# A change to a kernel

A Trainium2 kernel in Tile for eight cores. Each change is traced through the code before it is run; then its result is given, and at the end why.

## The inputs

From the reference program:

~~~python
kernel_name = 'mk_adj_seq_d1_adj_r2_a7f8b7'
~~~

The reference program's inputs, by name, type and shape, before any split over the cores:

~~~text
x: bfloat16 [8, 1024, 256]
adj: bfloat16 [8, 1024, 1024]
L0_gnn_Wq: bfloat16 [256, 256]
L0_gnn_bq: bfloat16 [256]
L0_gnn_Wk: bfloat16 [256, 256]
L0_gnn_bk: bfloat16 [256]
L0_gnn_Wv: bfloat16 [256, 256]
L0_gnn_bv: bfloat16 [256]
L0_gnn_Wo: bfloat16 [256, 256]
L0_gnn_bo: bfloat16 [256]
L0_gnn_gamma: bfloat16 [256]
L0_gnn_beta: bfloat16 [256]
~~~

## The kernel

This version passes the check below.

~~~python
import math
import concourse.bass as bass
from concourse import mybir
from concourse.libnrt import ArmIdentity, PhysicalAddress, get_dma_mask_from_physical
from concourse.masks import make_identity
BF = mybir.dt.bfloat16
F32 = mybir.dt.float32
AF = mybir.ActivationFunctionType
OP = mybir.AluOpType
N, D, H, DK = 1024, 256, 8, 32
NT = N // 128
CH = [(0, 2), (2, 2), (4, 2), (6, 1), (7, 1)]
SCALE = 1.0 / math.sqrt(DK)
SAFE, DOWN = 28.0, 2.0**-54
LOGICAL = [ArmIdentity(k, n=128).logical for k in range(128)]
def input_shard_spec():
    b = ("core_a", "core_b", "hbm")
    return {"x": (b, None, None), "adj": (b, None, None)}
def kernel(tc, ins, outs):
    nc = tc.nc
    x, adj, out = ins["x"][:, :, :], ins["adj"][:, :, :], outs[0][:, :, :]
    W = {k: ins["L0_gnn_W" + k][:, :] for k in "qkvo"}
    B = {k: ins["L0_gnn_b" + k][:] for k in "qkvo"}
    with (
        tc.tile_pool(name="const", bufs=1) as cp,
        tc.tile_pool(name="work", bufs=7) as wp,
        tc.tile_pool(name="small", bufs=4) as sp,
        tc.tile_pool(name="ps_s", bufs=3, space=bass.MemoryType.PSUM) as ps_s,
        tc.tile_pool(name="ps_o", bufs=1, space=bass.MemoryType.PSUM) as ps_o,
        tc.tile_pool(name="ps_m", bufs=1, space=bass.MemoryType.PSUM) as ps_m,
    ):
        ident = cp.tile([128, 128], BF, name="ident")
        make_identity(nc, ident[:])
        xr = x[0].rearrange("(p t) d -> p t d", t=NT)
        ar = adj[0].rearrange("(p t) k -> p t k", t=NT)
        xs = [cp.tile([128, 2, D], BF, name=f"xs{i}") for i in range(4)]
        wn = {k: cp.tile([128, 2, D], BF, name=f"wn_{k}") for k in "qkvo"}
        adjn = cp.tile([128, NT, N], BF, name="adjn")
        bqk = cp.tile([4, 128], BF, name="bqk")
        bv2 = cp.tile([2, 128], BF, name="bv2")
        bo = cp.tile([1, D], BF, name="bo")
        gb = cp.tile([128, 2, D], BF, name="gb")
        def load_x(eng, i):
            eng.dma_start(xs[i][:], xr[:, 2 * i : 2 * i + 2, :])
        def load_w(eng, k):
            eng.dma_start(wn[k][:], W[k].rearrange("(a p) d -> p a d", p=128))
        def load_adj(eng, c):
            t0, nt = CH[c]
            eng.dma_start(adjn[:, t0 : t0 + nt, :], ar[:, t0 : t0 + nt, :])
        load_x(nc.sync, 0)
        nc.scalar.dma_start(wn["k"][:, 0, :], W["k"][0:128, :])
        nc.sync.dma_start(wn["q"][:, 0, :], W["q"][0:128, :])
        nc.sync.dma_start(bqk[0:2, :], B["q"].rearrange("(g p) -> g p", p=128))
        nc.scalar.dma_start(bqk[2:4, :], B["k"].rearrange("(g p) -> g p", p=128))
        load_x(nc.sync, 1)
        load_x(nc.sync, 2)
        load_x(nc.sync, 3)
        load_w(nc.sync, "v")
        load_adj(nc.sync, 0)
        nc.sync.dma_start(wn["k"][:, 1, :], W["k"][128:256, :])
        nc.sync.dma_start(wn["q"][:, 1, :], W["q"][128:256, :])
        load_adj(nc.sync, 1)
        load_w(nc.sync, "o")
        nc.sync.dma_start(bv2[:], B["v"].rearrange("(g p) -> g p", p=128))
        nc.sync.dma_start(bo[:], B["o"].unsqueeze(0))
        nc.sync.dma_start(gb[:, 0, :], ins["L0_gnn_gamma"][:].unsqueeze(0).to_broadcast([128, D]))
        nc.sync.dma_start(gb[:, 1, :], ins["L0_gnn_beta"][:].unsqueeze(0).to_broadcast([128, D]))
        for c in range(2, len(CH)):
            load_adj(nc.sync, c)
        one = cp.tile([128, 128], BF, name="one")
        nc.vector.memset(one[:], 1.0)
        mhalf = cp.tile([128, 2], F32, name="mhalf")
        nc.vector.memset(mhalf[:], -0.5)
        heads = cp.tile([128, 4], BF, name="heads")
        nc.vector.memset(heads[:], 0.0)
        for h in range(4):
            nc.vector.memset(heads[h * DK : (h + 1) * DK, h : h + 1], 1.0)
        heads_f = cp.tile([128, 4], F32, name="heads_f")
        nc.vector.tensor_copy(heads_f[:], heads[:])
        warm = sp.tile([128, 1], F32, name="warm")
        nc.scalar.activation(warm[:], mhalf[:, 0:1], AF.Exp)
        wT = {k: cp.tile([128, 2, D], BF, name=f"wT_{k}") for k in "qkvo"}
        xT = cp.tile([128, 2, N], BF, name="xT")
        qT = cp.tile([128, 2, N], BF, name="qT")
        kT = cp.tile([128, 2, N], BF, name="kT")
        v_sb = cp.tile([128, NT, H, DK + 1], BF, name="v_sb")
        nc.vector.memset(v_sb[:, :, :, DK : DK + 1], 1.0)
        adjT = [cp.tile([128, NT, nt, 128], BF, name=f"adjT{c}") for c, (_, nt) in enumerate(CH)]
        bT = cp.tile([128, 4], F32, name="bT")
        bvT = cp.tile([128, 2], BF, name="bvT")
        brow = cp.tile([128, D], BF, name="brow")
        nc.gpsimd.memset(brow[:], 0.0)
        row0 = cp.tile([128, 128], BF, name="row0")
        nc.gpsimd.memset(row0[:], 0.0)
        nc.gpsimd.memset(row0[0:1, :], 1.0)
        onat = [cp.tile([128, 2, nt, 2, 128], BF, name=f"onat{c}") for c, (_, nt) in enumerate(CH)]
        oT = [cp.tile([128, 2, nt * 128], BF, name=f"oT{c}") for c, (_, nt) in enumerate(CH)]
        sq = cp.tile([128, 2, N], BF, name="sq")
        mx = cp.tile([128, 2], BF, name="mx")
        safe = cp.tile([1, 1], mybir.dt.int32, name="safe")
        ysb = [cp.tile([128, nt, D], BF, name=f"ysb{c}") for c, (_, nt) in enumerate(CH)]
        SETS = [[range(1, 8)] if c < len(CH) - 3 else [range(1, 4), range(4, 8)] for c in range(len(CH))]
        recv = [
            [cp.tile([128, len(rs), nt * D], BF, name=f"recv{c}_{i}") for i, rs in enumerate(SETS[c])]
            for c, (_, nt) in enumerate(CH)
        ]
        outv = out.rearrange("r (p t) d -> p r t d", t=NT)
        ET = mybir.EngineType
        ENGS = [ET.PE, ET.DVE, ET.Activation, ET.Pool, ET.SP]
        S_, V_ = nc.scalar, nc.vector
        LAST = len(CH) - 1
        fins = {}
        def ps(pool, shape, dt):
            if pool == "s":
                return ps_s.tile(shape, dt, name="s_ps", tag="s")
            if pool == "o":
                return ps_o.tile(shape, dt, name="o_ps", tag="o")
            return ps_m.tile(shape, dt, name="m_ps", tag="m")
        def evict(eng, dst, src, bias=None):
            if eng is nc.scalar:
                if bias is None:
                    nc.scalar.copy(dst, src)
                else:
                    nc.scalar.activation(dst, src, AF.Identity, bias=bias)
            elif bias is None:
                nc.vector.tensor_copy(dst, src)
            else:
                nc.vector.tensor_scalar(dst, src, bias, None, op0=OP.add)
        def w_mm(pt, k, gs):
            for a in range(2):
                for n, g in enumerate(gs):
                    nc.tensor.transpose(
                        pt[:, a, n * 128 : (n + 1) * 128], wn[k][:, g, a * 128 : (a + 1) * 128], ident[:]
                    )
        def x_mm(pt, i):
            for a in range(2):
                for j in range(2):
                    nc.tensor.transpose(
                        pt[:, a, j * 128 : (j + 1) * 128], xs[i][:, j, a * 128 : (a + 1) * 128], ident[:]
                    )
        def proj_mm(pp, k, g, i):
            for a in range(2):
                nc.tensor.matmul(
                    pp, wT[k][:, a, g * 128 : (g + 1) * 128], xT[:, a, i * 256 : (i + 1) * 256], start=(a == 0), stop=(a == 1)
                )
        def w_step(k, pool="m"):
            pt = ps(pool, [128, 2, 256], BF)
            w_mm(pt, k, [0, 1])
            return lambda: evict(V_, wT[k][:], pt[:])
        def wkq1_step():
            pt = ps("m", [128, 2, 2, 128], BF)
            w_mm(pt[:, 0], "k", [1])
            w_mm(pt[:, 1], "q", [1])
            def ev():
                evict(V_, wT["k"][:, :, 128:256], pt[:, 0])
                evict(V_, wT["q"][:, :, 128:256], pt[:, 1])
            return ev
        def p_step(k, g, pairs, pool="m", eng=V_):
            pp = ps(pool, [128, len(pairs) * 256], F32)
            for n, i in enumerate(pairs):
                proj_mm(pp[:, n * 256 : (n + 1) * 256], k, g, i)
            dst = (kT if k == "k" else qT)[:, g, pairs[0] * 256 : (pairs[-1] + 1) * 256]
            col = (2 if k == "k" else 0) + g
            return lambda: evict(eng, dst, pp[:], bias=bT[:, col : col + 1])
        def q1_step():
            pp = ps("m", [128, 2, 256], F32)
            for g in range(2):
                proj_mm(pp[:, g, :], "q", g, 1)
            def ev():
                for g in range(2):
                    evict(V_, qT[:, g, 256:512], pp[:, g, :], bias=bT[:, g : g + 1])
            return ev
        def v_step(i, pool="m"):
            pp = ps(pool, [128, 2, D], F32)
            for j in range(2):
                for a in range(2):
                    nc.tensor.matmul(
                        pp[:, j, :], xT[:, a, (2 * i + j) * 128 : (2 * i + j + 1) * 128], wT["v"][:, a, :],
                        start=(a == 0), stop=(a == 1),
                    )
            return lambda: evict(
                V_, v_sb[:, 2 * i : 2 * i + 2, :, 0:DK], pp[:].rearrange("p t (h d) -> p t h d", h=H)
            )
        def bvT_step(pool="m"):
            pt = ps(pool, [128, 2], BF)
            nc.tensor.transpose(pt[:], bv2[:], ident[0:2, 0:2])
            return lambda: nc.vector.tensor_copy(bvT[:], pt[:])
        def brow_step():
            pb = ps("m", [1, D], F32)
            for a in range(2):
                nc.tensor.matmul(pb[:], bvT[:, a : a + 1], wT["o"][:, a, :], start=(a == 0), stop=False)
            nc.tensor.matmul(pb[:], one[0:1, 0:1], bo[:], start=False, stop=True)
            return lambda: evict(V_, brow[0:1, :], pb[:])
        def adj_step(c, hf, pool="m"):
            nt = CH[c][1]
            nj = 8 // nt
            pt = ps(pool, [128, nj, nt, 128], BF)
            t0 = CH[c][0]
            src = adjn[:, t0 : t0 + nt, :].rearrange("p t (k j) -> p t j k", j=NT)
            for j in range(nj):
                for t in range(nt):
                    nc.tensor.transpose(pt[:, j, t, :], src[:, t, hf * nj + j, :], ident[:])
            return lambda: nc.vector.tensor_scalar(
                adjT[c][:, hf * nj : hf * nj + nj, :, :], pt[:], 1e-8, DOWN, op0=OP.max, op1=OP.mult
            )
        def o_step(c, gs, pool="m", eng=V_):
            nt = CH[c][1]
            pt = ps(pool, [128, len(gs), nt, 128], BF)
            for n, g in enumerate(gs):
                for t in range(nt):
                    nc.tensor.transpose(pt[:, n, t, :], onat[c][:, bass.ds(ok[0], 1), t, g, :].squeeze(1), ident[:])
            return lambda: evict(
                eng, oT[c][:, gs[0] : gs[-1] + 1, :], pt[:].rearrange("p g t q -> p g (t q)")
            )
        ok = [None]
        def sq_step(k, g):
            src = qT if k == "q" else kT
            nc.vector.tensor_tensor(sq[:, g, :], src[:, g, :], src[:, g, :], op=OP.mult)
        def norm_step(k):
            pn = ps("m", [128, 2, NT, 4], F32)
            for g in range(2):
                for t in range(NT):
                    nc.tensor.matmul(
                        pn[:, g, t, :], sq[:, g, t * 128 : (t + 1) * 128], heads[:], start=True, stop=True
                    )
            j = "qk".index(k)
            return lambda: nc.vector.tensor_reduce(
                mx[:, j : j + 1], pn[:].rearrange("p g t h -> p (g t h)"), axis=mybir.AxisListType.X, op=OP.max
            )
        def flag_step():
            pf = ps("m", [1, 2, 128], F32)
            for j in range(2):
                nc.tensor.matmul(pf[:, j, :], mx[:, j : j + 1], ident[:], start=True, stop=True)
            def ev():
                m2 = sp.tile([1, 2], F32, name="m2")
                nc.vector.tensor_reduce(m2[:], pf[:], axis=mybir.AxisListType.X, op=OP.max)
                pr = sp.tile([1, 1], F32, name="pr")
                nc.vector.tensor_tensor(pr[:], m2[:, 0:1], m2[:, 1:2], op=OP.mult)
                nc.vector.tensor_scalar(safe[:], pr[:], (SAFE / SCALE) ** 2, None, op0=OP.is_le)
            return ev
        def guarded():
            ok[0] = nc.values_load(safe[0:1, 0:1], engines=ENGS, min_val=0, max_val=1,
                                   skip_runtime_bounds_check_because="is_le gives 0 or 1")
            with tc.If(ok[0] == 0):
                true_max()
        def true_max():
            la = cp.tile([128, N], F32, name="la")
            lg = cp.tile([128, N], F32, name="lg")
            qh = cp.tile([128, 128], BF, name="qh")
            pq = cp.tile([128, NT, 128], BF, name="pq")
            pqT = cp.tile([128, NT, 128], BF, name="pqT")
            st = cp.tile([128, 4], F32, name="sm")
            res = cp.tile([128, NT, D], BF, name="res")
            with tc.For_i(0, NT, 1) as t:
                nc.vector.tensor_scalar(
                    la[:].rearrange("p (j k) -> p j k", j=NT),
                    adjn[:, bass.ds(t, 1), :].squeeze(1).rearrange("p (k j) -> p j k", j=NT),
                    1e-8, None, op0=OP.max,
                )
                nc.scalar.activation(la[:], la[:], AF.Ln)
                with tc.For_i(0, 2, 1) as g, tc.For_i(0, 4, 1) as r:
                    nc.vector.tensor_scalar(
                        qh[:], qT[:, bass.ds(g, 1), bass.ds(t * 128, 128)].squeeze(1), heads_f[:, bass.ds(r, 1)], None,
                        op0=OP.mult,
                    )
                    for hf in range(2):
                        sc = ps("m", [128, 512], F32)
                        nc.tensor.matmul(
                            sc[:], qh[:], kT[:, bass.ds(g, 1), hf * 512 : (hf + 1) * 512].squeeze(1), start=True, stop=True
                        )
                        nc.vector.scalar_tensor_tensor(
                            lg[:, hf * 512 : (hf + 1) * 512], sc[:], SCALE, la[:, hf * 512 : (hf + 1) * 512],
                            op0=OP.mult, op1=OP.add,
                        )
                    nc.vector.tensor_reduce(st[:, 0:1], lg[:], axis=mybir.AxisListType.X, op=OP.max)
                    nc.vector.tensor_scalar(st[:, 1:2], st[:, 0:1], -1.0, None, op0=OP.mult)
                    nc.scalar.activation(
                        pq[:].rearrange("p j k -> p (j k)"), lg[:], AF.Exp, bias=st[:, 1:2], accum_out=st[:, 2:3]
                    )
                    nc.vector.reciprocal(st[:, 3:4], st[:, 2:3])
                    pt = ps("m", [128, NT, 128], BF)
                    for j in range(NT):
                        nc.tensor.transpose(pt[:, j, :], pq[:, j, :], ident[:])
                    nc.vector.tensor_copy(pqT[:], pt[:])
                    po = ps("m", [128, DK], F32)
                    for j in range(NT):
                        nc.tensor.matmul(
                            po[:], pqT[:, j, :], v_sb[:, j, bass.ds(g * 4 + r, 1), 0:DK].squeeze(1),
                            start=(j == 0), stop=(j == NT - 1),
                        )
                    nc.vector.tensor_scalar(
                        res[:, bass.ds(t, 1), bass.ds((g * 4 + r) * DK, DK)].squeeze(1), po[:], st[:, 3:4], None,
                        op0=OP.mult,
                    )
            for c, (t0, nt) in enumerate(CH):
                nc.vector.tensor_copy(
                    onat[c][:, 0].rearrange("p t g d -> p t (g d)"), res[:, t0 : t0 + nt, :]
                )
            nc.scalar.activation(st[:, 0:1], st[:, 1:2], AF.Exp)
        pys = {}
        def y_res(c, pool="m"):
            t0, nt = CH[c]
            py = pys[c] = ps(pool, [128, nt, D], F32)
            for t in range(nt):
                tt = t0 + t
                nc.tensor.matmul(py[:, t, :], ident[:], xs[tt // 2][:, tt % 2, :], start=(t == 0), stop=False,
                                 skip_group_check=True)
                nc.tensor.matmul(py[:, t, :], row0[:], brow[:], start=False, stop=False, skip_group_check=True)
        def y_proj(c, gs):
            nt = CH[c][1]
            for t in range(nt):
                for g in gs:
                    nc.tensor.matmul(
                        pys[c][:, t, :], oT[c][:, g, t * 128 : (t + 1) * 128], wT["o"][:, g, :],
                        start=False, stop=(g == 1), skip_group_check=True,
                    )
        lns, pows = {}, {}
        def ln_a(c):
            nt = CH[c][1]
            st = sp.tile([128, nt, 6], F32, name="st")
            lns[c] = st
            for t in range(nt):
                nc.vector.bn_stats(st[:, t, :], pys[c][:, t, :])
        def ln_b(c):
            nt = CH[c][1]
            py, st = pys[c], lns[c]
            mv = sp.tile([128, nt, 2], F32, name="mv")
            rs = sp.tile([128, nt], F32, name="rs")
            z = sp.tile([128, nt, D], F32, name="z", bufs=2)
            for t in range(nt):
                nc.vector.bn_aggr(mv[:, t, :], st[:, t, :])
            nc.vector.tensor_scalar(rs[:], mv[:, :, 1], 1e-5, None, op0=OP.add)
            pows[c] = lambda: nc.gpsimd.tensor_tensor(rs[:], rs[:], mhalf[:, 0:nt], op=OP.pow)
            for t in range(nt):
                nc.vector.scalar_tensor_tensor(
                    z[:, t, :], py[:, t, :], mv[:, t, 0:1], gb[:, 0, :], op0=OP.subtract, op1=OP.mult
                )
            def fin():
                for t in range(nt):
                    nc.vector.scalar_tensor_tensor(
                        ysb[c][:, t, :], z[:, t, :], rs[:, t : t + 1], gb[:, 1, :], op0=OP.mult, op1=OP.add
                    )
            fins[c] = fin
        def ln_act(c):
            py = pys[c][:, 0, :]
            nm = sp.tile([128, 1], F32, name="nm")
            ss = sp.tile([128, 1], F32, name="ss")
            rs = sp.tile([128, 1], F32, name="rs1")
            z = sp.tile([128, D], F32, name="z1", bufs=1)
            junk = [sp.tile([128, D], F32, name=f"junk{i}", bufs=1) for i in range(2)]
            nc.scalar.activation(junk[0][:], py, AF.Identity, scale=-1.0 / D, accum_out=nm[:])
            nc.scalar.activation(junk[1][:], py, AF.Square, bias=nm[:], accum_out=ss[:])
            nc.gpsimd.tensor_scalar(rs[:], ss[:], 1.0 / D, 1e-5, op0=OP.mult, op1=OP.add)
            nc.gpsimd.tensor_tensor(rs[:], rs[:], mhalf[:, 0:1], op=OP.pow)
            def fin():
                nc.vector.scalar_tensor_tensor(z[:], py, nm[:], gb[:, 0, :], op0=OP.add, op1=OP.mult)
                nc.vector.scalar_tensor_tensor(ysb[c][:, 0, :], z[:], rs[:], gb[:, 1, :], op0=OP.mult, op1=OP.add)
            fins[c] = fin
        with tc.collective(
            replica_groups=[list(range(8))], shared_outs=[r[:] for rc in recv for r in rc], sems=sum(map(len, SETS))
        ) as cc:
            def exchange(c):
                t0, nt = CH[c]
                for arm in tc.SwitchCoreId([mybir.EngineType.Pool, mybir.EngineType.SP], n=128):
                    me = arm.logical % 8
                    base = int(arm) // 8 * 8
                    zero = next(PhysicalAddress.from_phys(k) for k in range(base, base + 8) if LOGICAL[k] % 8 == 0)
                    sem0 = sum(len(rs) for rs in SETS[:c])
                    if me:
                        i = next(i for i, rs in enumerate(SETS[c]) if me in rs)
                        cc.remote_dma(
                            recv[c][i][:, me - SETS[c][i][0], :],
                            ysb[c][:].rearrange("p t d -> p (t d)"),
                            remote_sem=cc.sems[sem0 + i],
                            pid=zero.pnc,
                            routing_id=zero.rid,
                            dma_engine_mask=get_dma_mask_from_physical(arm.pa.phys, zero.phys),
                        )
                    else:
                        if c == 0:
                            cc.wait_entry_barrier(synchronizes=[recv[0][0][:]])
                        nc.sync.dma_start(outv[:, 0, t0 : t0 + nt, :], ysb[c][:])
                        for i, rs in enumerate(SETS[c]):
                            total = sum(
                                bin(get_dma_mask_from_physical(k, zero.phys)).count("1")
                                for k in range(base, base + 8)
                                if LOGICAL[k] % 8 in rs
                            )
                            cc.wait_inc(cc.sems[sem0 + i], total, acquire=[recv[c][i][:]])
                            nc.sync.dma_start(
                                outv[:, rs[0] : rs[-1] + 1, t0 : t0 + nt, :],
                                recv[c][i][:].rearrange("p r (t d) -> p r t d", t=nt),
                            )
            bats = []
            for c, (t0, nt) in enumerate(CH):
                for g in range(2):
                    nb = 2 * nt
                    bats += [(c, g, i, nb) for i in range(nb)]
            n = len(bats)
            sps, pes, pms, ops = {}, {}, {}, {}
            fill = [None]
            def score(b):
                c, g, i, nb = bats[b]
                t0, nt = CH[c]
                nk = NT // nb
                s = [ps("s", [128, 2, nk, nt * 128], F32) for _ in range(2)]
                for k2 in range(nk):
                    kt = i * nk + k2
                    for h in range(4):
                        r = h * DK
                        nc.tensor.matmul(
                            s[h // 2][:, h % 2, k2, :],
                            kT[r : r + DK, g, kt * 128 : (kt + 1) * 128],
                            qT[r : r + DK, g, t0 * 128 : (t0 + nt) * 128],
                            start=True,
                            stop=True,
                        )
                sps[b] = s
            def soft(b):
                pes[b] = wp.tile([128, 4, 512], BF, name="pe")
                s = sps.pop(b)
                for lo, hi in [(0, 2), (2, 4)] if b < n - 1 else [(0, 2), (2, 3), (3, 4)]:
                    pr = lo // 2
                    nc.scalar.activation(
                        pes[b][:, lo:hi, :],
                        s[pr][:, lo - 2 * pr : hi - 2 * pr].rearrange("p h k q -> p h (k q)"),
                        AF.Exp,
                        scale=SCALE,
                    )
            def mask(b, eng, lo, hi):
                c, g, i, nb = bats[b]
                nt = CH[c][1]
                nk = NT // nb
                if b not in pms:
                    pms[b] = wp.tile([128, 4, nk, nt * 128], BF, name="pm", bufs=10)
                eng.tensor_tensor(
                    pms[b][:, lo:hi].rearrange("p h k q -> p h (k q)"),
                    pes[b][:, lo:hi, :],
                    adjT[c][:, i * nk : (i + 1) * nk, :, :]
                    .rearrange("p k t q -> p (k t q)")
                    .unsqueeze(1)
                    .to_broadcast([128, hi - lo, 512]),
                    op=OP.mult,
                )
            def pv(b, pool="o", keep=0):
                c, g, i, nb = bats[b]
                nt = CH[c][1]
                nk = NT // nb
                if i == 0:
                    full = ps(pool, [128, 512], F32)
                    ops[c, g] = full[:, 0 : nt * 4 * (DK + 1)].rearrange("p (t h d) -> p t h d", t=nt, h=4)
                    fill[0] = full
                o, pm = ops[c, g], pms[b]
                def hold():
                    for _ in range(keep):
                        nc.tensor.matmul(
                            fill[0][:, 384:512], ident[:], ident[:], start=False, stop=False, skip_group_check=True
                        )
                if i == nb - 1:
                    hold()
                for h in range(4):
                    for k2 in range(nk):
                        kt = i * nk + k2
                        for t in range(nt):
                            nc.tensor.matmul(
                                o[:, t, h, :],
                                pm[:, h, k2, t * 128 : (t + 1) * 128],
                                v_sb[:, kt, g * 4 + h, :],
                                start=(i == 0 and k2 == 0 and h == 0 and t == 0),
                                stop=(i == nb - 1 and k2 == nk - 1 and h == 3 and t == nt - 1),
                                skip_group_check=True,
                            )
                if i < nb - 1:
                    hold()
            def norm(b):
                c, g, i, nb = bats[b]
                nt = CH[c][1]
                if i == nb - 1:
                    o = ops[c, g]
                    rc = sp.tile([128, nt, 4, 1], F32, name="rc")
                    nc.vector.reciprocal(rc[:], o[:, :, :, DK : DK + 1])
                    nc.vector.tensor_tensor(
                        onat[c][:, 1, :, g, :].rearrange("p t (h d) -> p t h d", h=4),
                        o[:, :, :, 0:DK],
                        rc[:].to_broadcast([128, nt, 4, DK]),
                        op=OP.mult,
                    )
            with tc.manual_schedule(engines={ET.PE, ET.DVE, ET.Activation, ET.Pool}):
                wu = ps("m", [128, 512], F32)
                for _ in range(19):
                    nc.tensor.matmul(wu[:, 0:128], one[:], one[:], start=True, stop=True)
                x0 = ps("s", [128, 2, 256], BF)
                x_mm(x0, 0)
                evict(V_, xT[:, :, 0:256], x0[:])
                wk0 = ps("s", [128, 2, 128], BF)
                w_mm(wk0, "k", [0])
                evict(S_, wT["k"][:, :, 0:128], wk0[:])
                wq0 = ps("s", [128, 2, 128], BF)
                w_mm(wq0, "q", [0])
                evict(V_, wT["q"][:, :, 0:128], wq0[:])
                bp = ps("m", [128, 4], BF)
                nc.tensor.transpose(bp[:], bqk[:], ident[0:4, 0:4])
                nc.vector.tensor_copy(bT[:], bp[:])
                kp = ps("s", [128, 256], F32)
                proj_mm(kp[:], "k", 0, 0)
                qp = ps("s", [128, 256], F32)
                proj_mm(qp[:], "q", 0, 0)
                evict(V_, kT[:, 0, 0:256], kp[:], bias=bT[:, 2:3])
                evict(S_, qT[:, 0, 0:256], qp[:], bias=bT[:, 0:1])
                x1 = ps("o", [128, 2, 256], BF)
                x_mm(x1, 1)
                evict(V_, xT[:, :, 256:512], x1[:])
                score(0)
                p_step("k", 0, [1])()
                x2 = ps("o", [128, 2, 512], BF)
                x_mm(x2[:, :, 0:256], 2)
                x_mm(x2[:, :, 256:512], 3)
                evict(V_, xT[:, :, 512:1024], x2[:])
                A, C, D1, D2, D3, X = {}, {}, {}, {}, {}, {}
                def put(d, w, f):
                    d.setdefault(w, []).append(f)
                def step2(w, f, first=False):
                    put(C, w, lambda: D1.setdefault(w + 1, []).insert(0 if first else len(D1.get(w + 1, [])), f()))
                put(A, 0, lambda: p_step("k", 0, [2, 3], "o"))
                put(C, 0, lambda: adj_step(0, 0))
                put(A, 1, wkq1_step)
                put(C, 1, lambda: adj_step(0, 1, "o"))
                put(A, 2, lambda: p_step("k", 1, [0, 1]))
                put(A, 2, lambda: p_step("q", 1, [0], "o"))
                step2(3, lambda: p_step("k", 1, [2, 3], "o"))
                put(A, 3, lambda: w_step("v"))
                step2(3, lambda: v_step(0))
                step2(4, lambda: v_step(1, "o"))
                step2(5, q1_step)
                step2(5, lambda: v_step(2, "o"))
                step2(6, lambda: adj_step(1, 0))
                step2(6, lambda: v_step(3, "o"))
                step2(7, lambda: adj_step(1, 1))
                step2(4, lambda: w_step("o"))
                step2(7, lambda: bvT_step("o"), first=True)
                step2(8, brow_step)
                put(D2, 8, lambda: sq_step("k", 0))
                step2(9, lambda: p_step("q", 0, [2, 3]))
                put(D2, 9, lambda: sq_step("k", 1))
                step2(10, lambda: p_step("q", 1, [2, 3]))
                step2(11, lambda: norm_step("k"))
                step2(12, lambda: adj_step(2, 0))
                put(D2, 12, lambda: sq_step("q", 0))
                step2(13, lambda: adj_step(2, 1))
                put(D2, 13, lambda: sq_step("q", 1))
                step2(14, lambda: norm_step("q"))
                put(C, 15, flag_step)
                put(A, 16, lambda: adj_step(3, 0))
                GUARD = 17
                put(C, 17, lambda: adj_step(4, 0))
                for c, w in ((0, 18), (1, 22), (2, 26)):
                    put(A, w, lambda c=c: o_step(c, [0, 1]))
                    if c < 1:
                        w += 1
                        put(C, w, lambda c=c: y_res(c))
                    else:
                        put(A, w + 1, lambda c=c: y_res(c))
                    put(C, w + 1, lambda c=c: y_proj(c, [0, 1]))
                    put(D1, w + 2, lambda c=c: ln_a(c))
                    put(D2, w + 2, lambda c=c: ln_b(c))
                    put(X, w + 2, lambda c=c: pows[c]())
                    put(D2 if c == 2 else D3, w + 3 if c < 2 else 30, lambda c=c: fins[c]())
                    if c < 2:
                        put(X, w + 4, lambda c=c: exchange(c))
                put(A, 30, lambda: late(o_step(3, [0, 1])))
                put(C, 31, lambda: y_res(3, "s"))
                put(C, 31, lambda: y_res(4))
                put(X, 30, lambda: exchange(2))
                def late(e):
                    put(D2, 30, e)
                PV, nxt = {}, 0
                for w in range(8, n):
                    k = 2 if w in (8, 11, 14, 15, 21, 25) else 1
                    PV[w] = [b for b in range(nxt, nxt + k) if b <= w - 2]
                    nxt += len(PV[w])
                assert nxt == n - 2
                KEEP = {11: 4, 13: 2, 14: 3, 16: 6, 17: 6, 18: 3, 19: 3, 21: 2, 24: 5, 25: 2, 26: 3, 28: 7, 29: 4, 30: 5}
                p, l = LAST - 1, LAST
                def dmask(b):
                    if b < n - 1:
                        mask(b, nc.vector, 2 if pool2(b) else 1, 4)
                    else:
                        mask(b, nc.vector, 0, 2)
                        mask(b, nc.vector, 2, 3)
                        mask(b, nc.vector, 3, 4)
                def pool2(b):
                    return b < 5 or b == n - 2 or b < n - 3 and (b % 2 == 0 or b > n - 6)
                for w in range(n):
                    soft(w)
                    if w + 1 < n:
                        score(w + 1)
                    if w == GUARD:
                        guarded()
                    evs = [fn() for fn in A.get(w, [])]
                    for fn in D1.get(w, []):
                        fn()
                    for e in evs:
                        if e:
                            e()
                    if w:
                        dmask(w - 1)
                    pvs = PV.get(w, [])
                    for b in pvs[:1]:
                        pv(b, keep=KEEP.get(w, 0))
                        if b < n - 3:
                            norm(b)
                    for fn in D2.get(w, []):
                        fn()
                    for fn in C.get(w, []):
                        e = fn()
                        if e:
                            e()
                    for b in pvs[1:]:
                        pv(b)
                        norm(b)
                    for fn in D3.get(w, []):
                        fn()
                    if w < n - 1:
                        mask(w, nc.gpsimd, 0, 2 if pool2(w) else 1)
                    for fn in X.get(w, []):
                        fn()
                y_proj(p, [0, 1])
                ln_act(p)
                pv(n - 2, "s")
                dmask(n - 1)
                norm(n - 3)
                pv(n - 1)
                o_step(l, [0], "s", S_)()
                norm(n - 1)
                e = o_step(l, [1], "s", S_)
                y_proj(l, [0])
                e()
                fins[p]()
                exchange(p)
                y_proj(l, [1])
                ln_a(l)
                ln_b(l)
                pows[l]()
                fins[l]()
                exchange(l)
~~~

## The check

Each version is built for the chip and then run in the instruction-level simulator with its race detector on. The run must end, and the outputs must be finite and agree with the reference within bounds. A version can fail by a data race, a semaphore race, a deadlock, NaN or inf, wrong values, a read of memory that it has not written, or a refusal by the build. The simulator fills memory that was never written with NaN and refuses most reads of bytes that still belong to an earlier tile. Tile gives a tile its slot at its first write; tiles of one tag take their slots in the order in which the code first writes them, while other ready work may be reordered; a deadlock over slots is found when the kernel is built. The race detector takes semaphore waits and drains, with what follows from them, as order. Queue order serves between TensorE's matmuls and transposes, except in the row-tile case below; on another engine it does not order a compute instruction's write after an earlier compute instruction's read, whatever the distance. It also counts as data races, when nothing orders them, two engines on one PSUM bank and 32-partition quadrant, reads included; two matmuls from different row tiles of one tiling mode into one bank and quadrant; and two Pool instructions in which different Q7 cores both read or both write the same 16 partitions, the cores being counted from each operand's start partition. A wait on an engine's compute instruction covers its earlier compute instructions. Most reads of SBUF or PSUM bytes last written under another tensor's name are refused, padding included.

## Change 1, to the kernel above

~~~diff
--- before.py
+++ after.py
@@ -162,6 +162,16 @@
             dst = (kT if k == "k" else qT)[:, g, pairs[0] * 256 : (pairs[-1] + 1) * 256]
             col = (2 if k == "k" else 0) + g
             return lambda: evict(eng, dst, pp[:], bias=bT[:, col : col + 1])
+        def kq1_step():
+            pk, pq = ps("m", [128, 2, 256], F32), ps("o", [128, 256], F32)
+            proj_mm(pk[:, 0, :], "k", 1, 0)
+            proj_mm(pq[:], "q", 1, 0)
+            proj_mm(pk[:, 1, :], "k", 1, 1)
+            def ev():
+                evict(V_, kT[:, 1, 0:256], pk[:, 0, :], bias=bT[:, 3:4])
+                evict(V_, qT[:, 1, 0:256], pq[:], bias=bT[:, 1:2])
+                evict(V_, kT[:, 1, 256:512], pk[:, 1, :], bias=bT[:, 3:4])
+            return ev
         def q1_step():
             pp = ps("m", [128, 2, 256], F32)
             for g in range(2):
@@ -524,9 +534,8 @@
                 put(A, 0, lambda: p_step("k", 0, [2, 3], "o"))
                 put(C, 0, lambda: adj_step(0, 0))
                 put(A, 1, wkq1_step)
-                put(C, 1, lambda: adj_step(0, 1, "o"))
-                put(A, 2, lambda: p_step("k", 1, [0, 1]))
-                put(A, 2, lambda: p_step("q", 1, [0], "o"))
+                put(A, 1, lambda: adj_step(0, 1, "o"))
+                put(A, 2, kq1_step)
                 step2(3, lambda: p_step("k", 1, [2, 3], "o"))
                 put(A, 3, lambda: w_step("v"))
                 step2(3, lambda: v_step(0))
@@ -536,9 +545,9 @@
                 step2(6, lambda: adj_step(1, 0))
                 step2(6, lambda: v_step(3, "o"))
                 step2(7, lambda: adj_step(1, 1))
-                step2(4, lambda: w_step("o"))
+                step2(8, lambda: w_step("o"))
                 step2(7, lambda: bvT_step("o"), first=True)
-                step2(8, brow_step)
+                step2(16, brow_step)
                 put(D2, 8, lambda: sq_step("k", 0))
                 step2(9, lambda: p_step("q", 0, [2, 3]))
                 put(D2, 9, lambda: sq_step("k", 1))
@@ -579,7 +588,7 @@
                     PV[w] = [b for b in range(nxt, nxt + k) if b <= w - 2]
                     nxt += len(PV[w])
                 assert nxt == n - 2
-                KEEP = {11: 4, 13: 2, 14: 3, 16: 6, 17: 6, 18: 3, 19: 3, 21: 2, 24: 5, 25: 2, 26: 3, 28: 7, 29: 4, 30: 5}
+                KEEP = {11: 4, 13: 2, 14: 3, 16: 6, 17: 6, 18: 3, 19: 3, 21: 2, 24: 5, 25: 5, 26: 5, 28: 7, 29: 4, 30: 5}
                 p, l = LAST - 1, LAST
                 def dmask(b):
                     if b < n - 1:
~~~

### Trace

1. Hunks in order, without judgement.
 - New `kq1_step`: one "m" tile `pk` [128,2,256] F32 (2 KiB, one bank) and one "o" tile `pq` [128,256] F32. It writes `kT[:,1,0:512]` and `qT[:,1,0:256]`.
 - `adj_step(0, 1, "o")` moves from `C[1]` to `A[1]`, and two `p_step` calls in `A[2]` become `kq1_step`.
 - `w_step("o")` (pool "m") moves from window 4 to 8, and `brow_step` (pool "m") from window 8 to 16.
 - `KEEP[25]` goes 2 to 5 and `KEEP[26]` 3 to 5: more filler matmuls into `fill[0][:, 384:512]`.

2. `kq1_step` accumulation. `proj_mm` for `pk[:,0,:]` runs a=0 with start and a=1 with stop, then `pq` in its own bank, then `pk[:,1,:]`. Does the second start in `pk`'s bank damage the first group? The Trainium skill's PSUM page says a first matmul clears the bank's written bits but not its data. The `pk[:,0]` group is already complete at that point, so nothing accumulates onto it again. The columns are disjoint and the sums stand.

3. `kq1_step` inputs. It reads `wT["k"][:,:,128:256]` and `wT["q"][:,:,128:256]`. `wkq1_step` is in `A[1]` and its `ev` runs through `for e in evs` in window 1, before window 2. `xT[:, :, 0:512]` is evicted before the loop. Biases are `bT[:,3:4]` for k g=1 and `bT[:,1:2]` for q g=1, which equals `col = (2 if k == "k" else 0) + g`. The consumer is `score(4)` (c=0, g=1, i=0), called in window 3. Written in window 2, so the data is there.

4. Slots in windows 0 to 2. "m" and "o" each have `bufs=1`. In window 0, `p_step(...,"o")` is evicted in `evs`. In window 1, "m" goes to `wkq1_step` and "o" to `adj_step(0,1)`; both evictions are in that window's `evs`. DVE evicts in list order, and neither PE fill waits for the other's slot. In window 2, `pk` and `pq` are filled, then evicted together. Adding `C[0]`'s `adj_step(0,0)` in "m", evicted at once by `e()`, leaves both slots free at every handover. This part builds.

5. `adjT[0]` half 1 is now written earlier than before, while `mask(0)` and `mask(1)` read j 0 to 3 of half 0. Half 1 is first needed by batch 2. No reader precedes its writer.

6. `w_step("o")` in window 8. `step2(8, ...)` fills the "m" tile in `C[8]` and puts the eviction in `D1[9]`. Who holds "m" before? `adj_step(1,1)` is filled in `C[7]` and evicted in `D1[8]`, ahead of `C[8]`. The next "m" user, `p_step("q",0,[2,3])`, is in `C[9]`, after `D1[9]`. `wT["o"]` is first read by `brow_step` (16) and by `y_proj(0)` in window 20, so it is present.

7. `KEEP`. `hold` writes columns 384 to 511, while `o` uses `nt*4*33` = 264 or 132 columns. The written bits of those columns only affect data that nobody reads. More repeats in windows 25 and 26 change no value.

8. `brow_step` in window 16, values. `bvT` is evicted in `D1[8]`, `wT["o"]` in `D1[9]`, `bo` by DMA. `brow[0:1,:]` gets written in `D1[17]`; the first read is `y_res(0)` in `C[19]`. As data flow this is sound.

9. `brow_step` in window 16, slot. Order inside window 16: `A[16]` is `adj_step(3,0)` in "m", evicted in `evs`; then `C[16]` runs `pb = ps("m", [1, D], F32)` and its three matmuls. The returned eviction, `evict(V_, brow[0:1, :], pb[:])`, is not run there. `step2` inserts it into `D1[17]`. The single "m" slot therefore stays with `pb` when window 17 begins.

10. Window 17 by hand: `soft(17)`, `score(18)`, then `if w == GUARD: guarded()` with `GUARD = 17`, then `A`, and only then `for fn in D1.get(w, [])`. Does `guarded` need "m"? It opens `with tc.If(ok[0] == 0): true_max()`, and `true_max` allocates `sc = ps("m", [128, 512], F32)`, `pt` and `po`, all tag "m" with `bufs=1`. The first write of `sc`, a matmul inside the `If`, must take the slot from `pb`.

11. Can `pb` be released first? Its release depends on all its accessors, the last being the DVE copy in `D1[17]`. That copy is emitted after the `If`. The code stands under `tc.manual_schedule` with DVE and PE among its engines, so DVE keeps the written order, and `If` contents form a unit that outside instructions cannot enter. The `If` also holds DVE work depending on `sc` (`scalar_tensor_tensor(... sc[:] ...)`), ahead of the copy. So `sc` waits for the copy, and the copy waits for the block containing `sc`: a cycle.

12. Does the runtime flag avoid it? `safe` may be 1 so the block is skipped, but slots are assigned at build for both paths, and a slot deadlock is found there. Was "m" empty at the guard before? `flag_step` in `C[15]` is evicted at once, `norm_step("q")` in `D1[15]`, `adj_step(3,0)` within window 16, and the old `brow_step` finished in `D1[9]`. Nothing straddled window 17. The new placement is the only "m" tile that does.

13. Weighing. The new projections, the moved adjacency transposes, the later `w_step("o")` and the fillers close. The one fault is certain on every schedule: `pb` holds the sole "m" slot across `guarded()`, while its eviction sits behind it. The forecast is that the build stops with a deadlock over the "m" slot.

Verdict before the run: it deadlocks (chance of passing: 4 in 100).

### Result

The version deadlocked.

~~~text
concourse.bass_interp.DeadlockException: Deadlock detected!
Tile m_ps_1076 (needed by I-1029, BassTileConditionalBlock from kernel.py::254) is waiting for a slot of tag 'm' of pool 'ps_m' (bufs=1); all of that tag's slots are held by m_ps_1003.
If the tiles on a line above must be live at the same time, raise bufs= for their tag or give some of them another tag.
Core 0, ins I-1112, InstTensorCopy from kernel.py::126 deadlocked waiting for instruction I-1029, BassTileConditionalBlock from kernel.py::254 to start in instruction I-1112
Core 0, ins I-1113, InstTensorTensor from kernel.py::446 deadlocked waiting for instruction I-1112, InstTensorCopy from kernel.py::126 to start in instruction I-1113
Core 0, ins I-1114, InstMatmult from kernel.py::475 deadlocked waiting for instruction I-1029, BassTileConditionalBlock from kernel.py::254 to start in instruction I-1114
Core 0, ins I-1115, InstMatmult from kernel.py::475 deadlocked waiting for instruction I-1114, InstMatmult from kernel.py::475 to start in instruction I-1115
Core 0, ins I-1116, InstMatmult from kernel.py::475 deadlocked waiting for instruction I-1115, InstMatmult from kernel.py::475 to start in instruction I-1116
Core 0, ins I-1118, InstMatmult from kernel.py::475 deadlocked waiting for instruction I-11
~~~

## Trying a fix

Steps 9 to 11 found it: the likely `pb`, m_ps_1003, holds tag 'm'; I-1029, the guard, needs m_ps_1076, while I-1112, the likely copy to `brow`, waits behind I-1029. The listing is cut at "I-11". `brow_step` must fill and evict within window 16.

~~~diff
--- before.py
+++ after.py
@@ -548,5 +548,5 @@
                 step2(8, lambda: w_step("o"))
                 step2(7, lambda: bvT_step("o"), first=True)
-                step2(16, brow_step)
+                put(C, 16, brow_step)
                 put(D2, 8, lambda: sq_step("k", 0))
                 step2(9, lambda: p_step("q", 0, [2, 3]))
~~~

`adj_step(3, 0)` empties "m" in window 16 before `C[16]` fills `pb`, and `C` calls the returned eviction at once, ahead of `guarded()`. `brow` is still ready for `y_res(0)` in window 19, and `wT["o"]` and `bvT` are written by window 9. No tile or bank is added. The remaining risk is a fault in the new projections or the longer `KEEP` that the build failure hid; steps 2 to 7 hold against that. Chance of passing: 94 in 100.

The patched version passed the check.

The run confirms that evicting `pb` inside window 16 removes the deadlock for the check, and that the rest of change 1 passes with it; the patched version was not run on a chip. Window 16 is one choice and not a necessity, as the fix had it: this cycle needs `pb` filled before `guarded()` and evicted behind it, so a fill and an eviction on the same side of the guard avoid it. The patch keeps `brow_step` in window 16 and gives up only the postponed eviction, so `pb` no longer stays held into window 17. No printed line shows another "m" tile held across `guarded()`.

## Why change 1 failed

A conditional block is scheduled as one unit, so the release of a slot that it needs must not wait for an instruction ordered behind it. The rule follows from how `If` blocks are scheduled, and from `manual_schedule` keeping DVE in written order. Before the change, `step2(8, brow_step)` put the eviction in `D1[9]`, well ahead of `GUARD = 17`; change 1 put it in `D1[17]`, behind the block.

On a chip. The build stops while the instructions are being ordered, so no program exists and nothing reaches a chip.

The trace in hindsight. Steps 9 to 12 decided it, and they hold: the postponed eviction, the guard ahead of the `D1` loop, the slot needed inside the block, and its assignment at build whatever the flag. The pass of the patched version bears out steps 2 to 8 for the simulator, as part of the whole: `kq1_step`, the moved `adj_step(0, 1, "o")`, `w_step("o")` in window 8, the longer `KEEP` entries and `brow_step` computed in window 16 all remain there. No run tested any of them alone.

To carry over. When an eviction is postponed on an engine that keeps the written order, check whether a conditional block emitted in between needs a slot of the same tag that is still held; count the block's tiles even if the branch is rarely taken.
